# A change to a kernel

A Trainium2 kernel in raw Bass. Each change is traced through the code before it is run; then its result is given, and at the end why.

## The inputs

From the reference program:

~~~python
kernel_name = 'mk_macaron_d4_jaxref_r8_2a4abe'
~~~

The reference program's inputs, by name, type and shape:

~~~text
L0_attn_w: float32 [16, 256, 128]
L0_attn_Wq: float32 [128, 128]
L0_attn_Wk: float32 [128, 128]
L0_attn_Wv: float32 [128, 128]
L0_attn_Wr: float32 [128, 128]
L0_attn_u_bias: float32 [16, 8]
L0_attn_v_bias: float32 [16, 8]
L0_ffn_bn_gamma: float32 [128]
L0_ffn_bn_beta: float32 [128]
L0_ffn_w_q: float32 [2048, 128]
L0_ffn_keys_p: float32 [8, 32, 2, 128]
L0_ffn_down: float32 [8192, 128]
L0_ffn_up: float32 [8192, 128]
L1_attn_W_qkv: float32 [384, 128]
L1_attn_W_o: float32 [128, 128]
L1_ffn_wqkv: float32 [2, 128, 1536]
L1_ffn_q_scale: float32 [2, 64]
L1_ffn_k_scale: float32 [2, 64]
L1_ffn_wo: float32 [2, 512, 128]
L1_ffn_ln_g: float32 [2, 128]
L1_ffn_ln_b: float32 [2, 128]
L1_ffn_w1: float32 [2, 128, 682]
L1_ffn_b1: float32 [2, 682]
L1_ffn_w2: float32 [2, 341, 128]
L1_ffn_b2: float32 [2, 128]
L2_attn_W_q: float32 [128, 128]
L2_attn_W_k: float32 [128, 128]
L2_attn_W_v: float32 [128, 128]
L2_attn_b_q: float32 [128]
L2_attn_b_k: float32 [128]
L2_attn_b_v: float32 [128]
L2_ffn_router_w: float32 [128, 64]
L2_ffn_gate_w: float32 [64, 128, 64]
L2_ffn_up_w: float32 [64, 128, 64]
L2_ffn_down_w: float32 [64, 64, 128]
L2_ffn_shared_gate_w: float32 [128, 64]
L2_ffn_shared_up_w: float32 [128, 64]
L2_ffn_shared_down_w: float32 [64, 128]
L3_attn_latent_queries: float32 [1, 64, 16, 8]
L3_attn_W_k: float32 [128, 128]
L3_attn_W_v: float32 [128, 128]
L3_attn_W_g: float32 [1024, 128]
L3_attn_W_p: float32 [128, 128]
L3_ffn_w_gate: int32 [384, 128]
L3_ffn_w_up: int32 [384, 128]
L3_ffn_w_down: int32 [128, 384]
~~~

## The kernel

This version passes the check below. Parts that the changes do not touch are left out, as marked.

~~~python
from contextlib import ExitStack
import numpy as np
import concourse.bass as bass
from concourse import mybir
F32 = mybir.dt.float32
I32 = mybir.dt.int32
U32 = mybir.dt.uint32
ALU = mybir.AluOpType
ACT = mybir.ActivationFunctionType
AX = mybir.AxisListType.X
ds = bass.ds
P = 128
D = 128
NB = 16
L = 256
# ... lines 16 to 99 left out
        loaded = [ph.sem(f"loaded{q}") for q in range(4)]
# ... lines 101 to 167 left out
            loaded, zeroed, shifted, scaled = (ph.sem(n) for n in ("loaded", "zeroed", "shifted", "scaled"))
# ... lines 169 to 229 left out
def full_attention(nc, tag, R, XN, A, W, ident):
    scale = D ** -0.5
    with Phase(nc, tag) as ph:
        xs = ph.sb("xs", [P, L])
# ... lines 234 to 244 left out
        names = ("loaded cleared staged projected v_made v_copied qk_ready scored shifted exped summed shared turned "
                 "turned_copied valued trip_done passed").split()
        sm = {n: ph.sem(n) for n in names}
        with nc.Block() as block:
# ... lines 249 to 255 left out
            def _(pool):
                pool.memset(zeros[:, :], 0.0).then_inc(sm["cleared"], 1)
            @block.tensor
            def _(pe):
                pe.wait_ge(sm["loaded"], 64)
                with pe.Fori(0, NB) as b:
                    pe.wait_ge(sm["trip_done"], b + 1)
                    pe.wait_ge(sm["staged"], b + 1)
                    pe.matmul(PJ[:, 0:L], wq[:, :], xs[:, :], start=True, stop=True)
                    pe.matmul(PJ[:, L:2 * L], wk[:, :], xs[:, :], start=True, stop=True).then_inc(sm["projected"], 1)
                    for t in range(2):
                        o = pe.matmul(VP[:, t * P:(t + 1) * P], xs[:, t * P:(t + 1) * P], wv[:, :], start=True, stop=True)
                    o.then_inc(sm["v_made"], 1)
# ... lines 269 to 277 left out
                    for t in range(2):
# ... lines 279 to 281 left out
                        o.then_inc(sm["valued"], 1)
            @block.scalar
            def _(act):
                act.wait_ge(sm["loaded"], 64)
                with act.Fori(0, NB) as b:
# ... lines 287 to 290 left out
                    act.wait_ge(sm["v_made"], b + 1)
# ... lines 292 to 301 left out
            def _(dve):
                dve.sem_inc(sm["trip_done"], 1)
                dve.wait_ge(sm["loaded"], 64)
                dve.wait_ge(sm["cleared"], 1)
                with dve.Fori(0, NB) as b:
                    seq = ds(b * L, L)
                    dve.wait_ge(sm["trip_done"], b + 1)
                    dve.tensor_copy(xs[:, :], XN[:, seq]).then_inc(sm["staged"], 1)
                    for t in range(2):
                        dve.wait_ge(sm["scored"], 2 * b + t + 1)
                        dve.sem_inc(sm["passed"], 1)
# ... lines 313 to 319 left out
                    dve.wait_ge(sm["valued"], 2 * b + 2)
                    at = R[:, seq].rearrange("p (t q) -> p t q", t=2)
# ... lines 322 to 324 left out
def strip_attention(nc, tag, kind, R, XN, A, W, ident, shifted=None):
    rel = kind == "rel"
    NH, HD, G, WIN = 16, 8, 8, 384
# ... lines 328 to 334 left out
    with Phase(nc, tag) as ph:
        xs = ph.sb("xs", [P, L])
# ... lines 337 to 365 left out
        names = ("loaded cleared prepared staged projected prepped crossed parts_made split spread_qk spread_v strips_qk "
                 "strips_v x_made x_kept scored shifted exped turned et_copied valued ot_kept backed recips normed o_turned o_copied "
                 "final added v_made v_copied rp_made rp_kept rp_split rp_spread rp_ready passed").split()
        sm = {n: ph.sem(n) for n in names}
# ... lines 370 to 387 left out
        with nc.Block() as block:
            @block.sync
            def _(sp):
# ... lines 391 to 404 left out
                def held(sem, value):
                    until(sp, sem, value)
                    sp.sem_inc(sm["passed"], 1)
# ... lines 408 to 429 left out
            def _(pool):
                pool.tensor_copy(xs[:, :], XN[:, 0:L]).then_inc(sm["staged"], 1)
                pool.memset(strips[:, :, :, L:L + 2], 0.0).then_inc(sm["cleared"], 1)
                pool.memset(V[:, :, :, :, :], 0.0).then_inc(sm["cleared"], 1)
                pool.wait_ge(sm["cleared"], 2)
                pool.memset(V[:, :, :, :, HD:HD + 1], 1.0).then_inc(sm["cleared"], 1)
# ... lines 436 to 441 left out
                def stage(n):
                    if not isinstance(n, int) or n > 0:
                        pool.wait_ge(sm["v_made"], n)
                        pool.sem_inc(sm["passed"], 1)
                    pool.tensor_copy(xs[:, :], XN[:, ds(n * L, L)]).then_inc(sm["staged"], 1)
                def in_parts(done, whole_, rests, parts, before):
                    for n in range(3):
                        if n > 0:
                            pool.wait_ge(done, before + 2 * n)
                            pool.sem_inc(sm["passed"], 1)
# ... lines 452 to 456 left out
                def split(n, par):
                    if not rel:
                        pool.wait_ge(sm["parts_made"], 2 * n + 2)
                        pool.tensor_tensor(whole[:, :, :], cross[:, 0, :, :], cross[:, 1, :, :], ALU.add).then_inc(sm["prepped"], 1)
                    pool.wait_ge(sm["prepped"], n + 1)
                    if not isinstance(n, int) or n > 1:
                        pool.wait_ge(sm["spread_qk"], G * (n - 1))
                        if rel:
                            pool.wait_ge(sm["spread_v"], G * (n - 1))
                    pool.sem_inc(sm["passed"], 1)
                    in_parts(sm["split"], whole[:, :, :], (rest1[:, :, :], rest2[:, :, :]),
                             [part[:, par, k, :, :] for k in range(3)], 5 * n)
                split(0, 0)
                stage(1)
                split(1, 1)
                with pool.Fori(0, NB // 2 - 1) as i:
                    for s in range(2):
                        stage(2 * i + s + 2)
                        split(2 * i + s + 2, s)
            @block.tensor
            def _(pe):
# ... lines 478 to 486 left out
                def distance_rows(b, j, t):
# ... lines 488 to 494 left out
                    for at, first, n, row in ((0, 2 * L - own, own, t * P), (own, 0, WIN - own, t * P + 1)):
                        for h in range(2):
                            rows = slice(64 * h, 64 * h + 64)
                            o = pe.matmul(XP[:, h, at:at + n], strips[rows, g, 2, row:row + P], RP[rows, g, first:first + n],
# ... lines 499 to 521 left out
                def spread_out(b, j, which):
# ... lines 523 to 525 left out
                    if which == "qk":
                        until(pe, sm["strips_v" if rel else "strips_qk"], p)
                        until(pe, sm["split"], 5 * n + 5)
# ... lines 529 to 539 left out
                def values(b, j):
# ... lines 541 to 548 left out
                    for c in range(2):
                        first = 0 if rel or c == 0 else P
                        for h in range(4):
                            i = blocks.index((first // P, c))
                            o = pe.matmul(OT[32 * h:32 * h + 32, g // 2 % 2, first:L], V[:, j // G % 2, c, 2 * g - 2 + h, :],
                                          ET[:, j // 2 % 2, h, i:i + 2 - first // P, :], start=c == 0, stop=c == 1)
                    o.then_inc(sm["valued"], 1)
# ... lines 556 to 559 left out
                def project(n, left, right):
                    pe.matmul(EX[:, 0:L], left[:, :], xs[:, :], start=True, stop=True)
                    return pe.matmul(EX[:, L:2 * L], right[:, :], xs[:, :], start=True, stop=True)
                def make_values(n):
                    for t in range(2):
                        o = pe.matmul(EX[:, t * P:(t + 1) * P], xs[:, t * P:(t + 1) * P], wv[:, :], start=True, stop=True)
                    o.then_inc(sm["v_made"], 1)
# ... lines 567 to 570 left out
                def extras(b, j):
                    g, n = j % G, 2 * b + j // G
                    if g == 7 and inside(b, n + 2):
                        until(pe, sm["staged"], n + 3)
# ... lines 575 to 586 left out
                    if g == 4 and inside(b, n - 1):
                        until(pe, sm["normed"], 2 * n)
                        turn_out(n - 1).then_inc(sm["final" if rel else "o_turned"], 1)
                    if g == 5 and inside(b, n - 1) and not rel:
                        until(pe, sm["o_copied"], n)
                        pe.matmul(EX[:, 0:L], wo[:, :], oT[:, :], start=True, stop=True).then_inc(sm["final"], 1)
                    if g == 6 and inside(b, n + 1):
                        until(pe, sm["prepped" if rel else "parts_made"], n + 2 if rel else 2 * n + 4)
                        until(pe, sm["added"], n + 1)
# ... lines 596 to 616 left out
                pe.wait_ge(sm["staged"], 1)
# ... lines 618 to 625 left out
                pe.wait_ge(sm["cleared"], 3)
# ... lines 627 to 630 left out
            def _(act):
# ... lines 632 to 642 left out
                def keep_out(b, n, half):
                    if inside(b, n):
                        until(act, sm["valued"], 4 * n + 2 * half + 2)
# ... lines 646 to 661 left out
                def step(b, j):
# ... lines 663 to 675 left out
                    if g == 7 and inside(b, n + 1):
                        until(act, sm["v_made"], n + 2)
                        until(act, sm["valued"], 4 * n + 2)
# ... lines 679 to 686 left out
            def _(dve):
                dve.sem_inc(sm["added"], 1)
# ... lines 689 to 707 left out
                def shift(b, j, h):
# ... lines 709 to 714 left out
                    for t in range(2):
# ... lines 716 to 718 left out
                        dve.sem_inc(sm["passed"], 1)
                        dve.tensor_tensor_reduce(S[:, j % 2, h, t, 0:keys(t)], SC[:, h, t, 0:keys(t)], add, -scale, 3e38,
                                                 ALU.add, ALU.min, least[:, j % 2, h, t:t + 1]).then_inc(sm["shifted"], 1)
                def keep_turned(b, j, h):
                    if exists(b, j):
                        p = 16 * b + j
                        until(dve, sm["turned"], 2 * p + h + 1)
                        until(dve, sm["valued"], 8 * b + j // 2 - 1)
# ... lines 727 to 731 left out
                def keep_out(b, n, half):
                    if inside(b, n):
                        until(dve, sm["valued"], 4 * n + 2 * half + 2)
                        until(dve, sm["backed"], 2 * n)
                        dve.tensor_copy(OTs[:, 2 * half:2 * half + 2, :], OT[:, :, :]).then_inc(sm["ot_kept"], 1)
                def normalize(n, t):
                    rows = EX[:, :].rearrange("p (h c) -> p h c", h=NH)
                    until(dve, sm["backed"], 2 * n + t + 1)
                    until(dve, sm["final"], n)
                    dve.reciprocal(rec[:, t, :], rows[:, :, HD]).then_inc(sm["recips"], 1)
                    dve.wait_ge(sm["recips"], 2 * n + t + 1)
                    share = rec[:, t, :].rearrange("p (h o) -> p h o", o=1).broadcast_to([P, NH, HD])
                    dve.tensor_tensor(O[:, t, :, :], rows[:, :, 0:HD], share, ALU.mult).then_inc(sm["normed"], 1)
                def prepare(n):
                    until(dve, sm["projected"], n + 1)
                    until(dve, sm["split"], 5 * n)
# ... lines 748 to 756 left out
                def residual(n):
                    until(dve, sm["final"], n + 1)
                    dve.tensor_tensor(R[:, ds(n * L, L)], EX[:, 0:L], R[:, ds(n * L, L)], ALU.add).then_inc(sm["added"], 1)
# ... lines 760 to 787 left out
                    rotate(0, 0)
                    rotate(0, 1)
                steps(dve, step)
def window_attention(nc, tag, R, A, W, ident):
    NH, HD, VW = 8, 64, 512
    BF = mybir.dt.bfloat16
    with Phase(nc, tag) as ph:
        xs = ph.sb("xs", [P, 2, L])
        wq, wk, wv = (ph.sb(n, [P, VW]) for n in ("wq", "wk", "wv"))
        wo = ph.sb("wo", [P, 4, D])
        tab = ph.sb("tab", [P, 2, 2, 2, HD])
        qs = ph.sb("qs", [P, 2, 2, HD])
        band = ph.sb("band", [P, 2, L])
        identb = ph.sb("identb", [P, P], BF)
        mask0, mask1 = ph.sb("mask0", [P, 4, P], BF), ph.sb("mask1", [P, 2, 192], BF)
        back = ph.sb("back", [P, 1])
        sq, m1, m2 = (ph.sb(n, [P, 2, NH, HD]) for n in ("sq", "m1", "m2"))
        ssum, clipped, log, inv, near, fine = (ph.sb(n, [P, 2, 2 * NH]) for n in ("ssum", "clipped", "log", "inv", "near", "fine"))
        qk = ph.sb("qk", [P, 2, 2, NH, HD])
        QKT = ph.sb("QKT", [P, 2, 4, L])
        E0, E1 = ph.sb("E0", [P, NH, P]), ph.sb("E1", [P, NH, L])
        nmax, total, rec = (ph.sb(n, [P, 16]) for n in ("nmax", "total", "rec"))
        ETa, ETb = ph.sb("ETa", [P, 4, P]), ph.sb("ETb", [P, 4, P])
# ... lines 811 to 819 stand in the diff
        flat = (lambda ap: ap.rearrange("p w (h c) -> p w h c", c=HD))
        def first(n):
            return isinstance(n, int) and n == 0
        def last_one(n):
            return isinstance(n, int) and n == LAST
        def use(n, k):
            if last_one(n) and k > 2:
                k -= 1
            return 1 + 5 * n + k
        def used(n):
            return 2 if first(n) else 1 + 5 * n
        def sequences(engine, body):
            body(0, 0)
            with engine.Fori(0, (NB - 2) // 2) as i:
                for odd in range(2):
                    body(2 * i + 1 + odd, 1 - odd)
            body(LAST, LAST % 2)
        with nc.Block() as block:
            @block.sync
            def _(sp):
                load(sp, wq[:, :], W["q"], sm["loaded"])
                load(sp, wk[:, :], W["k"], sm["loaded"])
                load(sp, wv[:, :], W["v"], sm["loaded"])
                load(sp, wo[:, :, :], W["o"], sm["loaded"])
# ... lines 844 to 849 stand in the diff
                pool.memset(E1[:, :, :], 0.0).then_inc(sm["cleared"], 1)
                pool.memset(back[:, :], 10.0 * float(np.log(2.0))).then_inc(sm["back_set"], 1)
                pool.tensor_copy(identb[:, :], ident[:, :]).then_inc(sm["tables"], 1)
                pool.wait_ge(sm["loaded"], loads)
                pool.wait_ge(sm["cleared"], 2)
                for g in range(4):
                    pool.tensor_copy(mask0[:, g, :], band[:, 0, 0:P]).then_inc(sm["tables"], 1)
                for g in range(2):
# ... lines 858 to 866 stand in the diff
                        pool.wait_ge(sm["turned0"], turned)
                    pool.tensor_tensor(qk[:, t, :, :, :], m1[:, :, :, :], m2[:, :, :, :], ALU.add).then_inc(sm["rotated"], 1)
                def scale(n, t):
                    pool.wait_ge(sm["rotated"], 2 * n + t + 1)
                    pool.wait_ge(sm["refined"], 2 * n + t + 1)
                    one = qk[:, t, :, :, :].rearrange("p w h c -> p (w h) c")
                    share = fine[:, t, :].rearrange("p (h o) -> p h o", o=1).broadcast_to([P, 2 * NH, HD])
                    pool.tensor_tensor(one, one, share, ALU.mult).then_inc(sm["qk_ready"], 1)
                def weigh(n, u):
                    pool.wait_ge(sm["recips"], 3 * n + u + 1)
                    heads = slice(0, 8) if u == 0 else slice(4 + 4 * u, 8 + 4 * u)
                    E = E0[:, :, :] if u == 0 else E1[:, 4 * (u - 1):4 * u, 64:L]
                    n_heads, w = (8, P) if u == 0 else (4, 192)
# ... lines 880 to 901 stand in the diff
                        rotate(n + 1, 1, used(n))
                    weigh(n, 1)
                    if not last_one(n):
                        scale(n + 1, 1)
                        rotate(n + 2, 0, use(n, 2) + 1)
                    weigh(n, 2)
                sequences(pool, sequence)
            @block.tensor
            def _(pe):
                pe.wait_ge(sm["loaded"], loads)
                pe.wait_ge(sm["tables"], 9)
# ... lines 913 to 919 stand in the diff
                    pe.wait_ge(sm["squared"], 2 * n + 3)
                    for t in range(2):
                        last = pe.matmul(PJ[:, t, :], xs[:, par, t * P:(t + 1) * P], wv[:, :], start=True, stop=True)
                    last.then_inc(sm["v_made"], 1)
                def score(n, u):
                    if not (first(n) and u == 0):
                        pe.wait_ge(sm["exped"], 3 * n + u)
                    t, heads, w = (0, 4, P) if u == 0 else (1, 2, 192)
                    base = 0 if u < 2 else 2
                    for b in range(2):
                        m = mask0[:, :, :] if u == 0 else mask1[:, :, :]
                        pe.matmul(S[:, b, 0:heads * w], identb[:, :], m, start=True, stop=False, skip_group_check=True)
                    for g in range(heads):
                        for b in range(2):
                            rows = slice(64 * b, 64 * b + 64)
                            last = pe.matmul(S[:, b, g * w:(g + 1) * w], QKT[rows, 0, base + g, t * P:(t + 1) * P],
                                             QKT[rows, 1, base + g, t * 64:t * 64 + w], start=False, stop=True,
                                             skip_group_check=True)
                    last.then_inc(sm["scored"], 1)
                def turn(bank, at, blocks):
                    if not (isinstance(at, int) and at == 0):
                        pe.wait_ge(sm[f"copied{bank}"], at)
                    for i, block_ in enumerate(blocks):
                        last = pe.transpose(TU[:, bank, i * P:(i + 1) * P], block_, ident[:, :])
                    last.then_inc(sm[f"turned{bank}"], 1)
                def turn_unit(n, u, at):
                    pe.wait_ge(sm["weighed"], 3 * n + u + 1)
# ... lines 947 to 956 left out
                def output(n, par):
                    pe.wait_ge(sm["kept0"], n + 1)
                    pe.wait_ge(sm["kept1"], n + 1)
                    for g in range(4):
                        last = pe.matmul(OV[:, 1, 0:L], wo[:, g, :], oT[:, par, g, :], start=g == 0, stop=g == 3)
                    last.then_inc(sm["final"], 1)
                def attend(n, par, u, at):
                    pe.wait_ge(sm["v_copied"], n + 1)
                    if u == 0 and not first(n):
                        pe.wait_ge(sm["kept0"], n)
                    if u == 1 and not first(n):
                        pe.wait_ge(sm["added"], n)
                    for k in range(2):
                        pe.wait_ge(sm[f"copied{k}"], at + 1)
                    for g in range(4 if u == 0 else 2):
                        pair = g if u == 0 else 2 * (u - 1) + g
                        for c in range(1 if u == 0 else 2):
                            for k in range(2):
                                ET = (ETa, ETb)[k]
                                last = pe.matmul(OV[64 * k:64 * k + 64, min(u, 1), pair * P:(pair + 1) * P],
                                                 V[:, par, c, 2 * pair + k, :], ET[:, g if u == 0 else 2 * g + c, :],
                                                 start=c == 0, stop=u == 0 or c == 1)
                    last.then_inc(sm["valued"], 1)
                project(0, 0, 0)
                pe.wait_ge(sm["squared"], 1)
                project(0, 0, 1)
                pe.wait_ge(sm["squared"], 2)
# ... lines 984 to 986 left out
                pe.wait_ge(sm["copied1"], 1)
# ... lines 988 to 990 left out
                def sequence(n, par):
                    pe.wait_ge(sm["copied0"], used(n))
                    pe.wait_ge(sm["copied1"], used(n))
                    score(n, 1)
                    if not first(n):
                        turn_unit(n - 1, 2, use(n, 0))
                    if not last_one(n):
                        pe.wait_ge(sm["v_copied"], n + 1)
                        project(n + 1, 1 - par, 1)
                    if not first(n):
                        attend(n - 1, 1 - par, 2, use(n, 0))
                    score(n, 2)
                    turn_unit(n, 0, use(n, 1))
                    if not last_one(n):
                        turn_qk(n + 1, 0, use(n, 2))
                        pe.wait_ge(sm["squared"], 2 * n + 4)
                        project(n + 2, par, 0)
                    attend(n, par, 0, use(n, 1))
                    if not last_one(n):
                        pe.wait_ge(sm["copied0"], use(n, 2) + 1)
                        pe.wait_ge(sm["copied1"], use(n, 2) + 1)
                        score(n + 1, 0)
                    turn_unit(n, 1, use(n, 3))
                    if not first(n):
                        output(n - 1, 1 - par)
                    if not last_one(n):
                        values(n + 1, 1 - par)
                        turn_qk(n + 1, 1, use(n, 4))
                    attend(n, par, 1, use(n, 3))
                sequences(pe, sequence)
# ... lines 1021 to 1024 left out
            def _(act):
                act.preload_act_table_set("natural_log_exp_and_others")
                act.wait_ge(sm["back_set"], 1)
                def square(n, t):
                    act.wait_ge(sm["m_made"], 2 * n + t + 1)
                    if not (first(n) and t == 0):
                        act.wait_ge(sm["ssummed"], 2 * n + t)
                    act.activation(sq[:, :, :, :], flat(PJ[:, :, :]), ACT.Square).then_inc(sm["squared"], 1)
                def invert(n, t):
                    act.wait_ge(sm["clipped"], 2 * n + t + 1)
                    act.activation(log[:, t, :], clipped[:, t, :], ACT.Ln, scale=2.0 ** 20).then_inc(sm["logged"], 1)
                    act.wait_ge(sm["logged"], 2 * n + t + 1)
                    if not first(n):
                        act.wait_ge(sm["refined"], 2 * n + t - 1)
                    act.activation(inv[:, t, :], log[:, t, :], ACT.Exp, scale=-0.5, bias=back[:, 0:1]).then_inc(sm["inverted"], 1)
# ... lines 1040 to 1054 left out
                def copy_values(n, par):
                    act.wait_ge(sm["v_made"], n + 1)
                    act.activation(V[:, par, :, :, 0:HD], flat(PJ[:, :, :]), ACT.Copy).then_inc(sm["v_copied"], 1)
                def half(w, t):
                    return QKT[:, w, :, t * P:(t + 1) * P]
                act.wait_ge(sm["cleared"], 2)
# ... lines 1061 to 1070 left out
                def keep_first(n, par):
                    act.wait_ge(sm["valued"], 3 * n + 1)
                    act.activation(oT[:, par, :, 0:P], OV[:, 0, :].rearrange("p (g c) -> p g c", g=4), ACT.Copy).then_inc(sm["kept0"], 1)
                def sequence(n, par):
                    if not first(n):
                        copy(0, use(n, 0), ETa[:, :, :])
                    exponentials(n, 1)
                    if not last_one(n):
                        square(n + 1, 1)
                    copy(0, use(n, 1), ETa[:, :, :])
                    exponentials(n, 2)
                    if not last_one(n):
                        invert(n + 1, 1)
                        copy(1, use(n, 2), half(0, 0))
                        copy(0, use(n, 2), half(1, 0))
                        square(n + 2, 0)
                    copy(0, use(n, 3), ETa[:, :, :])
                    keep_first(n, par)
                    if not last_one(n):
                        exponentials(n + 1, 0)
                        copy(0, use(n, 4), half(1, 1))
                        copy_values(n + 1, 1 - par)
                        invert(n + 2, 0)
                sequences(act, sequence)
                copy(0, use(LAST, 4), ETa[:, :, :])
            @block.vector
            def _(dve):
                dve.wait_ge(sm["tables"], 9)
                def multiply(n, t):
                    dve.wait_ge(sm["qk_made"], 2 * n + t + 1)
                    if not (first(n) and t == 0):
                        dve.wait_ge(sm["rotated"], 2 * n + t)
# ... lines 1103 to 1107 left out
                    dve.tensor_tensor(m2[:, :, :, 32:HD], src[:, :, :, 0:32], table(1, 32, HD), ALU.mult).then_inc(sm["m_made"], 1)
                def sum_squares(n, t):
                    dve.wait_ge(sm["squared"], 2 * n + t + 1)
                    dve.tensor_reduce(ssum[:, t, :], sq[:, :, :, :].rearrange("p w h c -> p (w h) c"), AX, ALU.add).then_inc(sm["ssummed"], 1)
                    dve.wait_ge(sm["ssummed"], 2 * n + t + 1)
                    if not first(n):
                        dve.wait_ge(sm["refined"], 2 * n + t - 1)
                    dve.tensor_scalar(clipped[:, t, :], ssum[:, t, :], 1e-24, None, ALU.max).then_inc(sm["clipped"], 1)
                def refine(n, t):
                    dve.wait_ge(sm["inverted"], 2 * n + t + 1)
                    dve.tensor_tensor(near[:, t, :], inv[:, t, :], inv[:, t, :], ALU.mult).then_inc(sm["doubled"], 1)
                    dve.wait_ge(sm["doubled"], 2 * n + t + 1)
                    dve.scalar_tensor_tensor(near[:, t, :], near[:, t, :], -0.5, clipped[:, t, :], ALU.mult, ALU.mult).then_inc(sm["halved"], 1)
                    dve.wait_ge(sm["halved"], 2 * n + t + 1)
                    if not first(n):
# ... lines 1123 to 1131 left out
                def copy(at, dst):
                    dve.wait_ge(sm["turned1"], at + 1)
                    dve.tensor_copy(dst, TU[:, 1, :].rearrange("p (i c) -> p i c", i=4)).then_inc(sm["copied1"], 1)
                def invert(n, u):
                    dve.wait_ge(sm["exped"], 3 * n + u + 1)
                    heads = slice(0, 8) if u == 0 else slice(4 + 4 * u, 8 + 4 * u)
                    dve.reciprocal(rec[:, heads], total[:, heads]).then_inc(sm["recips"], 1)
                def keep_second(n, par):
                    dve.wait_ge(sm["valued"], 3 * n + 3)
                    dve.tensor_copy(oT[:, par, :, P:L], OV[:, 1, :].rearrange("p (g c) -> p g c", g=4)).then_inc(sm["kept1"], 1)
                def residual(n):
                    dve.wait_ge(sm["final"], n + 1)
                    at = R[:, ds(n * L, L)]
                    dve.tensor_tensor(at, OV[:, 1, 0:L], at, ALU.add).then_inc(sm["added"], 1)
# ... lines 1146 to 1158 left out
                def sequence(n, par):
                    largest(n, 1)
                    invert(n, 0)
                    if not first(n):
                        copy(use(n, 0), ETb[:, :, :])
                    if not last_one(n):
                        refine(n + 1, 0)
                        multiply(n + 1, 1)
                    largest(n, 2)
                    invert(n, 1)
                    copy(use(n, 1), ETb[:, :, :])
                    if not first(n):
                        keep_second(n - 1, 1 - par)
                    if not last_one(n):
                        sum_squares(n + 1, 1)
                        refine(n + 1, 1)
                        multiply(n + 2, 0)
                    if not last_one(n):
                        largest(n + 1, 0)
                    invert(n, 2)
                    copy(use(n, 3), ETb[:, :, :])
                    if not first(n):
                        residual(n - 1)
                    if not last_one(n):
                        sum_squares(n + 2, 0)
                        copy(use(n, 4), queries(1))
                sequences(dve, sequence)
# ... lines 1186 to 1188 left out
def gated_ffn(nc, tag, kind, R, XN, W):
# ... lines 1190 to 1194 left out
    with Phase(nc, tag) as ph:
# ... lines 1196 to 1200 left out
        names = "loaded weights_ready gate_made up_made gated hidden out_made trip_done".split()
        sm = {n: ph.sem(n) for n in names}
# ... lines 1203 to 1208 left out
        with nc.Block() as block:
# ... lines 1210 to 1225 left out
            def _(pe):
# ... lines 1227 to 1229 left out
                with pe.Fori(0, NBLK // U) as g:
# ... lines 1231 to 1237 left out
                    for k in range(U * NC):
                        s, c = k // NC, k % NC
                        x = XN[:, ds((U * g + s) * BLK, BLK)]
# ... lines 1241 to 1265 left out
            def _(dve):
                dve.sem_inc(sm["trip_done"], 1)
# ... lines 1268 to 1272 left out
                with dve.Fori(0, NBLK // U) as g:
                    def residual(s):
                        dve.wait_ge(sm["out_made"], U * g + s + 1)
                        at = ds((U * g + s) * BLK, BLK)
                        if gelu:
                            o = dve.scalar_tensor_tensor(R[:, at], OUT[:, s, :], b2[:, 0:1], R[:, at], ALU.add, ALU.add)
                        else:
                            o = dve.scalar_tensor_tensor(R[:, at], OUT[:, s, :], 0.5, R[:, at], ALU.mult, ALU.add)
# ... lines 1281 to 1301 left out
def latent_attention(nc, tag, X, XN, A, W, ident):
    scale = 8 ** -0.5
    NP_ = 8
    with Phase(nc, tag) as ph:
        xs, xopen = ph.sb("xs", [P, L]), ph.sb("xopen", [P, 2, 64])
# ... lines 1307 to 1323 left out
        names = ("loaded cleared staged k_made v_made parts_made k_ready v_copied scored s1_made smaxed s2_made s_exped "
                 "ssummed sinverted probs p_turned p_copied att_made att_ready g_made gmaxed g1_made g_exped gsummed "
                 "ginverted gates g_turned g_copied weighted w_copied final added").split()
        sm = {n: ph.sem(n) for n in names}
# ... lines 1328 to 1331 left out
        with nc.Block() as block:
            @block.sync
            def _(sp):
# ... lines 1335 to 1339 left out
                sp.wait_ge(sm["cleared"], 1)
# ... lines 1341 to 1343 left out
            def _(pool):
                pool.memset(lat[:, :, :], 0.0).then_inc(sm["cleared"], 1)
# ... lines 1346 to 1355 left out
            def _(pe):
                pe.wait_ge(sm["loaded"], loads)
                def open_sequence(n):
                    pe.wait_ge(sm["staged"], 2 * n + 2)
                    if not isinstance(n, int):
                        pe.wait_ge(sm["added"], n)
                        pe.wait_ge(sm["g1_made"], 4 * n)
                    pe.matmul(PJ[:, 0:L], wk[:, :], xs[:, :], start=True, stop=True)
                    pe.matmul(PJ[:, L:2 * L], wkx[:, :], xs[:, :], start=True, stop=True).then_inc(sm["k_made"], 1)
                    pe.matmul(PV[:, 0:P], xopen[:, :, :], wv[:, :], start=True,
                              stop=True).then_inc(sm["v_made"], 1)
                    for q in range(2):
                        pe.matmul(GA[:, q, :], xs[:, 0:P], wg[:, q * 512:(q + 1) * 512], start=True, stop=True).then_inc(sm["g_made"], 1)
                def scores(n):
# ... lines 1370 to 1377 left out
                    for q in range(2):
                        pe.wait_ge(sm["g1_made"], 4 * n + q + 1)
                        pe.matmul(GA[:, q, :], xs[:, P:L], wg[:, q * 512:(q + 1) * 512], start=True, stop=True).then_inc(sm["g_made"], 1)
                open_sequence(0)
                scores(0)
                with pe.Fori(0, NB) as b:
# ... lines 1384 to 1415 left out
                    pe.matmul(PJ[:, 0:L], wp[:, :], wt[:, :], start=True, stop=True).then_inc(sm["final"], 1)
            @block.scalar
            def _(act):
                def copy_values(n):
                    act.wait_ge(sm["v_made"], n + 1)
# ... lines 1421 to 1448 left out
            def _(dve):
                dve.sem_inc(sm["added"], 1)
                dve.wait_ge(sm["loaded"], loads)
                def stage(q):
                    if not isinstance(q, int):
                        dve.wait_ge(sm["g_made"], 4 * q)
                    dve.tensor_copy(xs[:, :], XN[:, ds(q * L, L)]).then_inc(sm["staged"], 1)
                    for n in range(2):
                        o = dve.tensor_copy(xopen[:, n, :], XN[:, ds(q * L + n * P, 64)])
                    o.then_inc(sm["staged"], 1)
# ... lines 1459 to 1483 left out
                stage(0)
                first_half(0)
                with dve.Fori(0, NB) as b:
                    stage(b + 1)
                    dve.wait_ge(sm["s_exped"], b + 1)
                    dve.tensor_reduce(ssum[:, :], pr[:, :, :], AX, ALU.add).then_inc(sm["ssummed"], 1)
                    dve.wait_ge(sm["ssummed"], b + 1)
# ... lines 1491 to 1503 left out
                    dve.wait_ge(sm["final"], b + 1)
                    at = ds(b * L, L)
                    dve.tensor_tensor(X[:, at], PJ[:, 0:L], X[:, at], ALU.add).then_inc(sm["added"], 1)
def product_key_experts(nc, tag, X, XN, A, W, ident, eps):
    NH, NK, E = 8, 32, 1024
    U = 2
    RING, SG_RING, W_RING = 8, 2, 4
    with Phase(nc, tag) as ph:
# ... lines 1512 to 1531 left out
        names = ("loaded stats moments sds invs scales negs affine fused_made fused_ready normed sim_made sim_copied "
                 "tops cands bests summed sigm weighed w_turned h_made h_on mixed out_made added passed").split()
        sm = {n: ph.sem(n) for n in names}
        loads = 16 * 6
        with nc.Block() as block:
# ... lines 1537 to 1549 left out
            def _(pool):
                def tile(t, s):
                    pool.wait_ge(sm["sim_copied"], t + 1)
                    for h in range(NH):
                        pool.wait_ge(sm["weighed"], NH * t + h + 1)
# ... lines 1555 to 1559 left out
            def _(pe):
# ... lines 1561 to 1568 left out
                def hidden(t):
                    for n in range(8):
                        if n == 4:
                            pe.wait_ge(sm["sim_copied"], t + 1)
                        o = pe.matmul(HT[:, n // 4, n % 4 * P:(n % 4 + 1) * P], down[:, n * P:(n + 1) * P], XN[:, ds(t * P, P)],
# ... lines 1574 to 1576 left out
                def tile(t, s):
# ... lines 1578 to 1580 left out
                    for h in range(NH):
                        if h == 4:
                            pe.wait_ge(sm["added"], t + 1)
                            hidden(t + 1)
                        pe.wait_ge(sm["weighed"], NH * t + h + 1 + RING)
# ... lines 1586 to 1599 left out
            def _(act):
# ... lines 1601 to 1605 left out
                def normed(t):
                    act.activation(xb[:, :], XN[:, ds(t * P, P)], ACT.Identity, bias=col[:, 3:4],
# ... lines 1608 to 1617 left out
                def tile(t, s):
                    for h in range(NH):
# ... lines 1620 to 1624 left out
                        act.wait_ge(sm["weighed"], NH * t + h + 1 + RING - SG_RING)
# ... lines 1626 to 1633 left out
            def _(dve):
                dve.sem_inc(sm["weighed"], RING)
                dve.sem_inc(sm["w_turned"], W_RING)
                dve.sem_inc(sm["mixed"], 2)
                dve.sem_inc(sm["added"], 1)
# ... lines 1639 to 1651 left out
                def best_of_sides(tile, slot):
                    dve.wait_ge(sm["sim_copied"], tile + 1)
                    dve.sem_inc(sm["passed"], 1)
# ... lines 1655 to 1657 left out
                def best_pairs(tile, slot):
# ... lines 1659 to 1663 left out
                    dve.sem_inc(sm["passed"], 1)
# ... lines 1665 to 1667 left out
                def tile(t, s):
                    dve.wait_ge(sm["bests"], t + 1)
                    for h in range(NH):
                        dve.wait_ge(sm["sigm"], NH * t + h + 1)
                        dve.wait_ge(sm["w_turned"], NH * t + h + 1)
                        dve.scalar_tensor_tensor(w[:, h % W_RING, :], S[:, h, :], best[:, s, h, 7:8], SG[:, h % SG_RING, :],
                                                 ALU.is_ge, ALU.mult).then_inc(sm["weighed"], 1)
# ... lines 1675 to 1682 left out
                    at = ds(t * P, P)
                    dve.scalar_tensor_tensor(X[:, at], OUT, 0.5, X[:, at], ALU.mult, ALU.add).then_inc(sm["added"], 1)
# ... lines 1685 to 1700 left out
def route(nc, tag, XN, A, W, ident, rows_dram, place, vals):
    with Phase(nc, tag) as ph:
# ... lines 1703 to 1705 left out
        xs = ph.sb("xs", [P, U, P])
# ... lines 1707 to 1711 left out
        before = ph.sb("before", [P, 2, NE])
        LR, CN = ph.ps("LR", [P, U, 512]), ph.ps("CN", [P, U, 512])
        names = ("loaded staged rows_made rows_copied rows_out scored gmaxed gtopped gopened masks topped lefted "
                 "selected tsums tclips tinvs wsels walls vals_made counted before_made poss places zeroed trip_done passed").split()
        sm = {n: ph.sem(n) for n in names}
        with nc.Block() as block:
            @block.sync
            def _(sp):
                for dst, src in ((wr, W["router"]), (tri, A["tri"]), (ones, A["ones"]), (token, A["token"])):
                    load(sp, dst[:, :], src, sm["loaded"])
                sp.sem_inc(sm["rows_out"], 16)
                with sp.Fori(0, NT // U) as g:
                    for s in range(U):
                        sp.wait_ge(sm["rows_copied"], U * g + s + 1)
                        sp.dma_start(rows_dram[ds((U * g + s) * P, P), :], rows[:, s, :]).then_inc(sm["rows_out"], 16)
                sp.wait_ge(sm["rows_out"], 16 * NT + 16)
            @block.tensor
            def _(pe):
                pe.wait_ge(sm["loaded"], 64)
                pe.wait_ge(sm["zeroed"], 1)
                with pe.Fori(0, NT // U) as g:
                    pe.wait_ge(sm["trip_done"], g + 1)
                    for s in range(U):
                        pe.wait_ge(sm["staged"], U * g + s + 1)
                        pe.matmul(LR[:, s, 0:NE], xs[:, s, :], wr[:, :], start=True, stop=True)
                        pe.transpose(LR[:, s, P:2 * P], xs[:, s, :], ident[:, :]).then_inc(sm["rows_made"], 1)
# ... lines 1738 to 1743 left out
            def _(act):
                with act.Fori(0, NT // U) as g:
                    act.wait_ge(sm["trip_done"], g + 1)
                    act.wait_ge(sm["rows_out"], 16 * U * g + 16)
                    for s in range(U):
                        act.activation(xs[:, s, :], XN[:, ds((U * g + s) * P, P)], ACT.Copy).then_inc(sm["staged"], 1)
# ... lines 1750 to 1755 left out
            def _(dve):
                dve.sem_inc(sm["trip_done"], 1)
                dve.sem_inc(sm["before_made"], 1)
# ... lines 1759 to 1761 left out
                with dve.Fori(0, NT // U) as g:
# ... lines 1763 to 1768 left out
                    for s in range(U):
                        dve.wait_ge(sm["gmaxed"], at(s))
                        dve.sem_inc(sm["passed"], 1)
# ... lines 1772 to 1780 left out
                    for s in range(U):
                        dve.wait_ge(sm["masks"], at(s))
                        dve.sem_inc(sm["passed"], 1)
                        dve.max(top[:, s, :], masked[:, s, :]).then_inc(sm["topped"], 1)
                    for s in range(U):
                        dve.wait_ge(sm["topped"], at(s))
                        dve.sem_inc(sm["passed"], 1)
# ... lines 1788 to 1801 left out
                    for s in range(U):
                        dve.wait_ge(sm["tinvs"], at(s))
                        dve.wait_ge(sm["wsels"], at(s))
                        one = vals[:, ds(U * g + s, 1), :, :].rearrange("p o n c -> p (o n) c")
                        dve.tensor_scalar(one[:, :, 1:3], wsel[:, s, :].rearrange("p (n e) -> p n e", e=2), tinv[:, s:s + 1],
                                          2.5, ALU.mult, ALU.mult).then_inc(sm["walls"], 1)
                        dve.tensor_copy(one[:, :, 0], token[:, ds(U * g + s, 1)].broadcast_to([P, NE // 2])).then_inc(sm["vals_made"], 1)
# ... lines 1809 to 1813 left out
                    for s in range(U):
                        dve.wait_ge(sm["poss"], at(s))
                        o = dve.tensor_tensor(place[:, ds(U * g + s, 1), :].rearrange("p o e -> p (o e)"), pos[:, s, :],
                                              sel[:, s, :], ALU.mult)
                    o.then_inc(sm["trip_done"], 1)
def find_slots(nc, tag, A, place, vals, info):
# ... lines 1820 to 1823 left out
    with Phase(nc, tag) as ph:
        slot1 = ph.sb("slot1", [P, GE, 64])
        R = 6
        hot = ph.sb("hot", [P, R, GE * CAP], BF)
# ... lines 1828 to 1832 left out
        names = "loaded slots zeroed split hots used summed first_sum trip_done".split()
        sm = {n: ph.sem(n) for n in names}
# ... lines 1835 to 1837 left out
        with nc.Block() as block:
# ... lines 1839 to 1844 left out
            def _(dve):
                dve.sem_inc(sm["trip_done"], 1)
                dve.tensor_copy(p9[:, :, 0:3], v3).then_inc(sm["split"], 1)
                dve.wait_ge(sm["split"], 1)
                dve.tensor_tensor(r1, v3, p9[:, :, 0:3], ALU.subtract).then_inc(sm["split"], 1)
                dve.wait_ge(sm["split"], 2)
                dve.tensor_copy(p9[:, :, 3:6], r1).then_inc(sm["split"], 1)
                dve.wait_ge(sm["split"], 3)
                dve.tensor_tensor(r2, r1, p9[:, :, 3:6], ALU.subtract).then_inc(sm["split"], 1)
                dve.wait_ge(sm["split"], 4)
                dve.tensor_copy(p9[:, :, 6:9], r2).then_inc(sm["split"], 1)
                dve.wait_ge(sm["slots"], 1)
                with dve.Fori(0, NE // GE) as g:
                    for n in range(NT):
                        if n >= R:
                            dve.wait_ge(sm["used"], NT * g + n - R + 1)
                        else:
                            dve.wait_ge(sm["trip_done"], g + 1)
                        a = place[:, n, ds(g * GE, GE)].rearrange("p (e o) -> p e o", o=1).broadcast_to([P, GE, CAP])
                        dve.tensor_tensor(hot[:, n % R, :].rearrange("p (e c) -> p e c", e=GE), a, slot1[:, :, :],
# ... lines 1865 to 1871 left out
                    dve.tensor_tensor(info[:, ds(g * NPG, NPG), :], tot[:, :, 0, :], pair_sum[:, :, :],
                                      ALU.add).then_inc(sm["trip_done"], 1)
            @block.tensor
            def _(pe):
                pe.wait_ge(sm["zeroed"], 1)
                pe.wait_ge(sm["split"], 5)
                with pe.Fori(0, NE // GE) as g:
                    pe.wait_ge(sm["trip_done"], g + 1)
                    pe.matmul(IN[:, 0, 0:9 * NPG], zero[:, :], zero[:, 0:9 * NPG], start=True, stop=True, skip_group_check=True)
                    for n in range(NT):
                        pe.wait_ge(sm["hots"], NT * g + n + 1)
                        for q in range(NPG):
                            o = pe.matmul(IN[:, 0, 9 * q:9 * q + 9], hot[:, n % R, q * P:(q + 1) * P],
                                          part[:, n, ds(g * NPG + q, 1), :].rearrange("p o c -> p (o c)"),
# ... lines 1886 to 1890 left out
def run_experts(nc, tag, A, W, ident, rows_dram, info, Eout):
    U = 4
    NPAIR = NE // 2
    with Phase(nc, tag) as ph:
# ... lines 1895 to 1901 left out
        names = ("loaded toks wss own_in idxs turned copied gu_made gated ups hids outs trip_done passed".split()
                 + [f"{what}{s}" for what in ("gathered", "weights") for s in range(U)])
        sm = {n: ph.sem(n) for n in names}
# ... lines 1905 to 1907 left out
        with nc.Block() as block:
            @block.sync
            def _(sp):
                load(sp, own[:, :], A["block64"], sm["own_in"])
                with sp.Fori(0, NPAIR // U) as g:
                    sp.wait_ge(sm["trip_done"], g + 1)
                    for s in range(U):
                        n = U * g + s
                        w = sm[f"weights{s}"]
                        load(sp, wgt[:, s, :, :], gate_w[ds(n, 1)].rearrange("o h e i -> h (o e) i"), w)
                        load(sp, wut[:, s, :, :], up_w[ds(n, 1)].rearrange("o h e i -> h (o e) i"), w)
                        load(sp, wdt[:, s, :], down_w[ds(n, 1)].rearrange("o p h -> (o p) h"), w)
            @block.gpsimd
            def _(pool):
                with pool.Fori(0, NPAIR // U) as g:
                    pool.wait_ge(sm["trip_done"], g + 1)
                    for s in range(U):
                        pool.wait_ge(sm["idxs"], U * g + s + 1)
                        pool.sem_inc(sm["passed"], 1)
# ... lines 1927 to 1956 left out
            def _(dve):
                dve.sem_inc(sm["trip_done"], 1)
# ... lines 1959 to 1964 left out
                with dve.Fori(0, NPAIR // U) as g:
                    dve.wait_ge(sm["trip_done"], g + 1)
                    for s in range(U):
                        dve.tensor_copy(idx[:, s:s + 1], tok[:, ds(U * g + s, 1)]).then_inc(sm["idxs"], 1)
# ... lines 1969 to 1974 left out
                    for s in range(U):
                        dve.wait_ge(sm["outs"], U * g + s + 1)
                        o = dve.tensor_scalar(Eout[:, ds(U * g + s, 1), :].rearrange("p o c -> p (o c)"), IO[:, s, P:2 * P],
                                              ws[:, ds(U * g + s, 1)], None, ALU.mult)
                    o.then_inc(sm["trip_done"], 1)
def combine(nc, tag, X, XN, W, info, Eout):
# ... lines 1981 to 1984 left out
    with Phase(nc, tag) as ph:
        lane = ph.sb("lane", [P, T])
        R = 4
        hot = ph.sb("hot", [P, R, BLK], BF)
# ... lines 1989 to 1993 left out
        names = ("loaded counted g_made u_made gated hids hots used out_made trip_done "
                 "part0 part1 part2 rest1 rest2").split()
        sm = {n: ph.sem(n) for n in names}
        def chunk(ap, c):
            return ap[:, c * CH:(c + 1) * CH, :].rearrange("p n c -> p (n c)")
        with nc.Block() as block:
# ... lines 2000 to 2016 left out
            def _(pe):
                pe.wait_ge(sm["loaded"], 48)
                with pe.Fori(0, NBLK) as g:
                    x = XN[:, ds(g * BLK, BLK)]
# ... lines 2021 to 2023 left out
                    for n in range(NPAIR):
# ... lines 2025 to 2027 left out
                        for k in range(3):
                            o = pe.matmul(OUT[:, :], part[:, k, n, :], hot[:, n % R, :], start=n == 0 and k == 0, stop=False)
# ... lines 2030 to 2048 left out
            def _(dve):
                dve.sem_inc(sm["trip_done"], 1)
                dve.wait_ge(sm["counted"], 1)
                with dve.Fori(0, NBLK) as g:
                    at = ds(g * BLK, BLK)
                    for n in range(NPAIR):
                        if n >= R:
                            dve.wait_ge(sm["used"], NPAIR * g + n - R + 1)
                        else:
                            dve.wait_ge(sm["trip_done"], g + 1)
                        dve.tensor_scalar(hot[:, n % R, :], lane[:, at], info[:, n, 0:1], None, ALU.is_equal).then_inc(sm["hots"], 1)
# ... lines 2060 to 2076 left out
            loaded = ph.sem("loaded")
# ... lines 2078 to 2134 left out
def laid_out(inputs):
# ... lines 2136 to 2148 left out
    q, k, v = np.split(w["L1_attn_W_qkv"], 3, axis=0)
# ... lines 2150 to 2152 left out
    q, k, v = np.split(w["L1_ffn_wqkv"], 3, axis=2)
# ... lines 2154 to 2184 left out
~~~

## The check

Each version is built for the chip and then run in the instruction-level simulator with its race detector on. The run must end, and the outputs must be finite and agree with the reference within bounds. A version can fail by a data race, a semaphore race, a deadlock, NaN or inf, wrong values, a read of memory that it has not written, or a refusal by the build. The simulator fills memory that was never written with NaN and refuses most reads of bytes that still belong to an earlier tile.

## Change 1, to the kernel above

~~~diff
--- before.py
+++ after.py
@@ -811,9 +811,9 @@
         V = ph.sb("V", [P, 2, 2, NH, HD])
         oT = ph.sb("oT", [P, 2, 4, L])
         PJ, S, TU, OV = (ph.ps(n, [P, 2, 512]) for n in ("PJ", "S", "TU", "OV"))
-        names = ("loaded cleared tables back_set staged qk_made v_made squared m_made ssummed clipped logged inverted "
+        names = ("loaded cleared tables back_set staged0 staged1 qk_made v_made squared m_made ssummed clipped logged inverted "
                  "doubled halved refined rotated qk_ready v_copied scored maxed exped turned0 turned1 copied0 "
-                 "copied1 valued recips weighed kept0 kept1 final added").split()
+                 "copied1 valued recips weighed kept0 kept1 final added passed").split()
         sm = {n: ph.sem(n) for n in names}
         loads = 16 * 7
         LAST = NB - 1
@@ -844,6 +844,18 @@
                 load(sp, tab[:, :, :, :, :], A["xpos_rows"], sm["loaded"])
                 load(sp, qs[:, :, :, :], W["qk_scale_rows"], sm["loaded"])
                 load(sp, band[:, :, :], A["band"], sm["loaded"])
+                def stage(n, par):
+                    sp.dma_start(xs[0:64, par, :], R[0:64, ds(n * L, L)]).then_inc(sm[f"staged{par}"], 16)
+                    sp.dma_start(xs[64:P, par, 1:L], R[64:P, ds(n * L, L - 1)]).then_inc(sm[f"staged{par}"], 16)
+                def sequence(n, par):
+                    if not last_one(n):
+                        sp.wait_ge(sm["v_made"], n + 1)
+                        sp.sem_inc(sm["passed"], 1)
+                        stage(n + 2, par)
+                sp.wait_ge(sm["cleared"], 2)
+                stage(0, 0)
+                stage(1, 1)
+                sequences(sp, sequence)
             @block.gpsimd
             def _(pool):
                 pool.memset(xs[:, :, :], 0.0).then_inc(sm["cleared"], 1)
@@ -858,9 +870,6 @@
                     pool.tensor_copy(mask1[:, g, :], band[:, 1, 64:L]).then_inc(sm["tables"], 1)
                 for t in range(2):
                     pool.tensor_tensor(tab[:, t, :, :, :], tab[:, t, :, :, :], qs[:, :, :, :], ALU.mult).then_inc(sm["tables"], 1)
-                def stage(n, par):
-                    pool.tensor_copy(xs[0:64, par, :], R[0:64, ds(n * L, L)]).then_inc(sm["staged"], 1)
-                    pool.tensor_copy(xs[64:P, par, 1:L], R[64:P, ds(n * L, L - 1)]).then_inc(sm["staged"], 1)
                 def rotate(n, t, turned):
                     pool.wait_ge(sm["m_made"], 2 * n + t + 1)
                     if not first(n):
@@ -880,22 +889,12 @@
                     share = rec[:, heads].rearrange("p (h o) -> p h o", o=1).broadcast_to([P, n_heads, w])
                     pool.tensor_tensor(E, E, share, ALU.mult).then_inc(sm["weighed"], 1)
                 pool.wait_ge(sm["tables"], 9)
-                stage(0, 0)
-                stage(1, 1)
-                pool.wait_ge(sm["staged"], 4)
                 rotate(0, 0, 0)
                 scale(0, 0)
                 rotate(0, 1, 0)
                 scale(0, 1)
                 rotate(1, 0, 1)
                 def sequence(n, par):
-                    if not last_one(n):
-                        pool.wait_ge(sm["v_made"], n + 1)
-                        pool.wait_ge(sm["rotated"], 2 * n + 3)
-                        if not first(n):
-                            pool.wait_ge(sm["weighed"], 3 * n)
-                        stage(n + 2, par)
-                        pool.wait_ge(sm["staged"], 2 * n + 6)
                     weigh(n, 0)
                     if not last_one(n):
                         scale(n + 1, 0)
@@ -913,7 +912,7 @@
                 pe.wait_ge(sm["cleared"], 2)
                 def project(n, par, t):
                     x = xs[:, par, t * P:(t + 1) * P]
-                    pe.wait_ge(sm["staged"], 2 * n + 2)
+                    pe.wait_ge(sm[f"staged{par}"], 16 * (n - par) + 32)
                     pe.matmul(PJ[:, 0, :], x, wq[:, :], start=True, stop=True)
                     pe.matmul(PJ[:, 1, :], x, wk[:, :], start=True, stop=True).then_inc(sm["qk_made"], 1)
                 def values(n, par):
~~~

### Trace

1. Hunks in order.
- Names: `staged` becomes `staged0 staged1`, and `passed` is added, so two more semaphores in the phase.
- Sync block: `stage` and `sequence` appear on `sp`. Two DMAs per stage copy R to `xs[0:64, par, :]` and `xs[64:P, par, 1:L]`, each adding 16 to `staged{par}`, after `cleared` 2 and later after `v_made`.
- Pool: the old `stage` helper goes.
- Pool: both prologue stage calls, the `staged` 4 wait, and in `sequence` the waits on `v_made`, `rotated`, `weighed` and `staged` go.
- PE: `project` waits on `staged{par}` for `16 * (n - par) + 32`.

2. Names and semaphore space. `staged0`, `staged1` and `passed` are all in the split list that builds `sm`. The f-string `f"staged{par}"` needs a Python integer: `sequences` passes 0, `1 - odd` and `LAST % 2`, all integers, and PE passes `par` or `1 - par`. The list holds under forty names against the 256 hardware semaphores on the core, of which some are reserved. No printed line still uses `sm["staged"]` in this function. Nothing missing here.

3. Does PE wait for the right count? One stage adds 2 x 16 = 32. For parity 0 the stages are n = 0, 2, ..., 16, the k-th leaving 32(k+1). The wait for n = 0 is 32, for n = 2 it is 64, for n = 8 it is 160, and for n = 16 it is 288; nine stages give 288. For parity 1: n = 1 gives 32, n = 3 gives 64, n = 15 gives 16*14+32 = 256; eight stages give 256. The counts agree.

4. Could a partial count pass the wait? The Trainium skill's DMA page warns that two DMAs in flight on one semaphore can fill each other's counts. Here both DMAs of one stage share it, but the wait asks for the whole sum, so both must land fully. Could stage n+2 add to the same semaphore while PE still waits for n? `sp` issues it only after `sp.wait_ge(sm["v_made"], n + 1)`. That increment comes from `values(n)`, behind PE's waits in `project(n, par, 0)` and `project(n, par, 1)`. The other in-flight stage uses the other semaphore. So no mixed fill.

5. Write after read on xs. At n = 0, `stage(2, 0)` overwrites `xs[:, 0, :]`. Its readers are the projections of sequence 0 and `values(0)`, whose last matmul carries `v_made`. The tensor page says matmuls complete in program order, so `v_made` 1 covers the earlier readers. A middle trip, n = 7: wait 8, then `stage(9, 1)`; `values(7)` was issued in PE's sequence 6, after `project(7, 1, 1)`. At n = 14: wait 15, then `stage(16, 0)`. The slot is free each time.

6. First write against the memset. `pool.memset(xs[:, :, :], 0.0)` adds to `cleared`, and the E1 memset adds the second. `sp.wait_ge(sm["cleared"], 2)` needs both, so the DMAs follow the clearing. Column 0 of partitions 64 to 127 stays zero because the second DMA writes from column 1 onward: 255 floats from `ds(n * L, L - 1)` into `1:L`, shapes matching. PE also waits for `cleared` 2 before reading that column.

7. Is there a cycle? PE's `sequence(0)` reaches `project(2, 0, 0)`, which needs `staged0` 64, hence `v_made` 1. That must come from `values(0)` before the loop; the prologue lines 984 to 990 are partly hidden, but the unchanged `attend(0, ...)` needs `v_copied` 1, hence `v_made` 1, and the only printed in-loop call is `values(n + 1, ...)`. `values(1)` occurs in sequence 0, so `stage(3, 1)` is released before `project(3, 1, 0)` in sequence 1. At sequence 14 `values(15)` comes late, but `stage(16)` needs only `v_made` 15, made in sequence 13. SP's loads precede the `cleared` wait and Pool's memsets do not depend on staging. The chain advances.

8. Does R race? `residual(n)` writes columns nL to (n+1)L, after `final`, downstream of PE's wait on the staging of n. `stage(n + 2)` reads later columns that residual has not touched. Reads at n = 16 go to R columns 4096 to 4351; the old `stage(n + 2, par)` at n = 14 covered the same columns, so the address is not new. R's allocation is left out. Earlier writers of R belong to another phase; the phase code is left out too.

9. What did Pool's removed waits protect? `rotated` 2n+3 is the completion of `rotate(n + 1, 0)`; `scale(n + 1, 0)` asks exactly `2 * (n + 1) + 0 + 1` = 2n+3 itself. `weighed` 3n is the end of `weigh(n - 1, 2)`, which wrote E1 heads 4 to 7; the next Pool instruction `weigh(n, 0)` touches E0, and `weigh(n, 1)` touches E1 heads 0 to 3. No overlap remains.

10. Did the removed `v_made` wait order other Pool writes? `rotate(n + 1, 1, used(n))` overwrites `qk[:, 1]`, read by `turn_qk(n, 1)`. That transpose is issued after `values(n)`, so `v_made` n+1 never covered it; the retained `turned0` wait does that work. `rotate(n + 2, 0)` follows the `use(n, 2) + 1` wait. `weigh` waits for `recips`, which follows `exped`. Some waits in `rotate` are hidden but not changed.

11. DMA legality. Source and destination are both fp32 in SBUF, with no cast or accumulate, so the SP queue suffices. Partition comes from dim 0, 64 in each, and the column offset of one float is 4-byte aligned. R's start is register-held inside the loop; other DMAs printed use `ds` on DRAM, and the Trainium skill does not say that a moving SBUF source is refused. Descriptors number 64-odd per DMA, far under the per-engine limit. Completion at the end: `project(16, 0, 0)` waits 288 and `project(15, 1, 1)` waits 256, so no DMA is left unawaited.

12. Weighing. Staging moves to another queue with per-parity semaphores, exact counts and a guard on reuse. The riskiest new access is the DMA overwrite of `xs[:, par, :]` while PE may still read it; `sp.wait_ge(sm["v_made"], n + 1)` closes it. The leftover doubt is the dynamic SBUF source in a DMA. The forecast is a pass.

Verdict before the run: it passes the check (chance of passing: 85 in 100).

### Result

The version passed the check. It also gave the right result on a Trainium2 chip.

## Why change 1 passed

A near version failed with a semaphore race:

~~~text
SemaphoreRace: PE (I-7451) waits for semaphore $104 l1a_att0_staged >= 32, which can be met by SP (I-7239) (incremented it to 16), SP (I-7240) (incremented it to 32) and also by SP (I-7241) (incremented it to 48), SP (I-7242) (incremented it to 64): on hardware the wait may pass after either.
~~~

From that version to this one:

~~~diff
--- before.py
+++ after.py
@@ -812,5 +812,5 @@
         oT = ph.sb("oT", [P, 2, 4, L])
         PJ, S, TU, OV = (ph.ps(n, [P, 2, 512]) for n in ("PJ", "S", "TU", "OV"))
-        names = ("loaded cleared tables back_set staged qk_made v_made squared m_made ssummed clipped logged inverted "
+        names = ("loaded cleared tables back_set staged0 staged1 qk_made v_made squared m_made ssummed clipped logged inverted "
                  "doubled halved refined rotated qk_ready v_copied scored maxed exped turned0 turned1 copied0 "
                  "copied1 valued recips weighed kept0 kept1 final added passed").split()
@@ -846,6 +846,6 @@
                 load(sp, band[:, :, :], A["band"], sm["loaded"])
                 def stage(n, par):
-                    sp.dma_start(xs[0:64, par, :], R[0:64, ds(n * L, L)]).then_inc(sm["staged"], 16)
-                    sp.dma_start(xs[64:P, par, 1:L], R[64:P, ds(n * L, L - 1)]).then_inc(sm["staged"], 16)
+                    sp.dma_start(xs[0:64, par, :], R[0:64, ds(n * L, L)]).then_inc(sm[f"staged{par}"], 16)
+                    sp.dma_start(xs[64:P, par, 1:L], R[64:P, ds(n * L, L - 1)]).then_inc(sm[f"staged{par}"], 16)
                 def sequence(n, par):
                     if not last_one(n):
@@ -913,5 +913,5 @@
                 def project(n, par, t):
                     x = xs[:, par, t * P:(t + 1) * P]
-                    pe.wait_ge(sm["staged"], 32 * n + 32)
+                    pe.wait_ge(sm[f"staged{par}"], 16 * (n - par) + 32)
                     pe.matmul(PJ[:, 0, :], x, wq[:, :], start=True, stop=True)
                     pe.matmul(PJ[:, 1, :], x, wk[:, :], start=True, stop=True).then_inc(sm["qk_made"], 1)
~~~

The place most easily broken is the count that `project` waits for, because `stage(0, 0)` and `stage(1, 1)` are issued back to back and their four DMAs are in flight together. The near version put all four on one `staged`. The message says PE's wait for 32 can be met by increments to 16 and 32, and also by those to 48 and 64, which are likely the second stage's two DMAs. A total of 32 then does not say whose bytes have landed.

Here `sm[f"staged{par}"]` gives each half of `xs` its own semaphore, and the wait `16 * (n - par) + 32` equals the total of that parity's stages: 32, 64, up to 288 for n = 16, and 32 up to 256 for n = 15. The two DMAs of one stage still share a semaphore, but the wait asks for both in full.

The next stage on that semaphore follows `sp.wait_ge(sm["v_made"], n + 1)`. That increment comes from `values(n)`, behind PE's waits for stage n, and it also frees the buffer. The deciding rule, one semaphore per in-flight slot, is on the Trainium skill's DMA page, and the message agrees. The near version on a chip: not run.

The trace in hindsight. Steps 3 and 4 decided it: the counts per parity, and the argument that neither the other parity's stage nor the next one on the same semaphore can fill a wait. Step 5 closed the reuse of `xs`. Step 10 is false in one remark, that some waits in `rotate` are hidden: the diff's hunk and the lines after it print `rotate` whole, with its waits on `m_made` and `turned0` alone. Its argument stands.

Step 7 leans partly on the left-out PE prologue, step 8 on R's unseen allocation, and step 11 on an unseen default dtype of `ph.sb`. The result settles that the build accepts a DMA whose SBUF source offset moves with the loop, and that R columns 4096 to 4351 can be read.

To carry over. When staging moves from a compute engine to DMAs with two buffers in flight, give each buffer its own semaphore, wait for the full sum of its DMAs, and check that the next DMA on that semaphore is issued only after the wait has passed, or after the increments that the wait counts.
